# A change to a kernel

A Trainium2 kernel in Tile for eight cores. Each change is traced through the code before it is run; then its result is given, and at the end why.

## The inputs

From the reference program:

~~~python
kernel_name = 'mk_adaln_d1_jaxref_r4_297c4b'
~~~

The reference program's inputs, by name, type and shape, before any split over the cores:

~~~text
L0_attn_hidden_states: bfloat16 [2, 2048, 256]
L0_attn_ln_gamma: bfloat16 [256]
L0_attn_ln_beta: bfloat16 [256]
L0_attn_W_qkv: bfloat16 [768, 256]
L0_attn_b_qkv: bfloat16 [768]
L0_attn_W_out: bfloat16 [256, 256]
L0_attn_b_out: bfloat16 [256]
L0_ffn_gate_w: bfloat16 [8, 256]
L0_ffn_gate_b: bfloat16 [8]
L0_ffn_w1: bfloat16 [8, 256, 256]
L0_ffn_b1: bfloat16 [8, 256]
L0_ffn_w2: bfloat16 [8, 256, 256]
L0_ffn_b2: bfloat16 [8, 256]
L0_ffn_w3: bfloat16 [8, 256, 256]
L0_ffn_b3: bfloat16 [8, 256]
L0_c: bfloat16 [2, 256]
L0_wmod: bfloat16 [256, 1536]
~~~

## The kernel

This version passes the check below.

~~~python
import numpy as np
import concourse.bass as bass
import concourse.tile as tile
from concourse import mybir
from concourse.libnrt import (
    PhysicalAddress,
    get_dma_mask_from_physical,
    logical_to_physical_core_id,
)
from concourse.masks import make_identity
F32 = mybir.dt.float32
BF = mybir.dt.bfloat16
U32 = mybir.dt.uint32
ALU = mybir.AluOpType
ACTF = mybir.ActivationFunctionType
ET = mybir.EngineType
EPS = 1e-5
VW = 17
SLOT = 512 + 2 * 16 * VW
BLOCKS = [(0, 0, 128), (1, 0, 128), (2, 0, 128), (3, 0, 128)]
HALF, POS = (0, 1, 0, 1), (0, 0, 1, 1)
KEYS = [(0, 0), (0, 2), (0, 1), (1, 0), (1, 2), (0, 3), (2, 0), (2, 2), (3, 0), (3, 2)]
KEYS += [(d, t) for d in (1, 2, 3) for t in (1, 3)]
RATE = 0.75
def input_shard_spec():
    return {
        "L0_attn_hidden_states": ("core_a", ("core_b", "hbm"), None),
        "L0_c": ("core_a", None),
    }
def _phys(arm, r):
    chip = arm.logical - arm.logical % 8
    return logical_to_physical_core_id(chip + r, arm.node_id_4, trn_type="TRN2")
def _engines(mask, n, taken=0):
    mine = [e for e in range(16) if (mask & ~taken) >> e & 1][:n]
    assert len(mine) == n
    return sum(1 << e for e in mine)
def kernel(tc, ins, outs):
    nc = tc.nc
    V, S, P, T = nc.vector, nc.scalar, nc.gpsimd, nc.tensor
    g = lambda n: ins["L0_" + n]
    x_d, c_d, wmod_d = g("attn_hidden_states"), g("c"), g("wmod")
    out_d = outs[0]
    nb = len(BLOCKS)
    with (
        tc.sbuf_pool(name="sb", bufs=1) as sb,
        tc.sbuf_pool(name="wk", bufs=2) as wk,
        tc.psum_pool(name="ps", bufs=1) as ps,
    ):
        rot = [6, 7]
        def bank(k, shape, dt=F32, name="bk"):
            return ps.tile(shape, dt, offset=2048 * k, name=name)
        def otile(shape, dt=F32):
            rot.append(rot.pop(0))
            return bank(rot[-1], shape, dt, "o")
        res = sb.tile([128, 4, 256], BF, name="res")
        gbuf = sb.tile([128, 4, 8, 256], BF, name="gbuf")
        rslow = sb.tile([128, 4, 256], BF, name="rslow")
        gslow = sb.tile([128, 4, 8, 256], BF, name="gslow")
        rall = sb.tile([128, 4, 17], F32, name="rall")
        flag = sb.tile([128, 2], BF, name="flag")
        gflag = sb.tile([128, 8, 2], BF, name="gflag")
        ok = sb.tile([1, 1], mybir.dt.int32, name="ok")
        cc = sb.tile([128, 2], BF, name="cc")
        nc.scalar.dma_start(out=cc[:], in_=c_d[0].rearrange("(c p) -> p c", p=128))
        xt = sb.tile([128, 4, 256], BF, name="xt")
        xv = x_d[0].rearrange("(t p) f -> p t f", p=128)
        nc.sync.dma_start(out=xt[:, 0:2], in_=xv[:, 0:2])
        wm = sb.tile([128, 2, 512], BF, name="wm")
        wm2 = sb.tile([128, 2, 1024], BF, name="wm2")
        wmv = wmod_d[:, :].rearrange("(c p) n -> p c n", p=128)
        nc.sync.dma_start(out=wm[:], in_=wmv[:, :, 0:512])
        wqkv = sb.tile([128, 6, 256], BF, name="wqkv")
        wqv = g("attn_W_qkv")[:, :].rearrange("(n p) f -> p n f", p=128)
        nc.sync.dma_start(out=wqkv[:, 0:4], in_=wqv[:, 0:4])
        pcol = sb.tile([128, 10], BF, name="pcol")
        nc.sync.dma_start(out=pcol[:, 0:2], in_=g("attn_ln_gamma")[:].rearrange("(c p) -> p c", p=128))
        nc.sync.dma_start(out=xt[:, 2:4], in_=xv[:, 2:4])
        nc.sync.dma_start(out=wqkv[:, 4:6], in_=wqv[:, 4:6])
        nc.sync.dma_start(out=pcol[:, 2:4], in_=g("attn_ln_beta")[:].rearrange("(c p) -> p c", p=128))
        nc.sync.dma_start(out=pcol[:, 4:10], in_=g("attn_b_qkv")[:].rearrange("(c p) -> p c", p=128))
        tab = np.zeros((128, 14), np.float32)
        par = (np.arange(128) // 16) % 2
        tab[:, 0] = 0.25 * (par == 0)
        tab[:, 1] = 0.25 * (par == 1)
        tab[:, 2:10] = np.arange(8)
        for r in range(4):
            tab[32 * r : 32 * r + 32, 10 + r] = 1.0
        tab_d = nc.inline_tensor(tab)
        ct = sb.tile([128, 14], F32, name="ct")
        nc.sync.dma_start(ct[:], tab_d[:])
        nc.sync.dma_start(out=wm2[:], in_=wmv[:, :, 512:1536])
        wo = sb.tile([128, 2, 256], BF, name="wo")
        nc.sync.dma_start(out=wo[:], in_=g("attn_W_out")[:, :].rearrange("(n p) f -> p n f", p=128))
        rows = sb.tile([24, 256], BF, name="rows")
        nc.sync.dma_start(out=rows[0:8, :], in_=g("ffn_gate_w")[:, :])
        nc.sync.dma_start(out=rows[8:16, :], in_=g("ffn_b1")[:, :])
        nc.sync.dma_start(out=rows[16:24, :], in_=g("ffn_b2")[:, :])
        bo = sb.tile([128, 256], BF, name="bo")
        nc.sync.dma_start(out=bo[:], in_=g("attn_b_out")[:].partition_broadcast(128))
        gateb = sb.tile([128, 8], BF, name="gateb")
        nc.sync.dma_start(out=gateb[:], in_=g("ffn_gate_b")[:].partition_broadcast(128))
        b3 = sb.tile([8, 256], BF, name="b3")
        nc.sync.dma_start(out=b3[:], in_=g("ffn_b3")[:, :])
        w1 = sb.tile([128, 8, 2, 256], BF, name="w1")
        w2 = sb.tile([128, 8, 2, 256], BF, name="w2")
        w3 = sb.tile([128, 8, 2, 256], BF, name="w3")
        order = tc.manual_schedule(engines={ET.PE, ET.Activation, ET.DVE, ET.Pool})
        order.__enter__()
        warm = sb.tile([128, 1], F32, name="warm")
        V.memset(warm[:], 0.0)
        S.activation(warm[:], warm[:], ACTF.Exp)
        negsel = sb.tile([128, 16], F32, name="negsel")
        nhalf = sb.tile([128, 4], F32, name="nhalf")
        V.memset(nhalf[:], -0.5)
        idb = sb.tile([128, 128], BF, name="idb")
        make_identity(nc, idb[:])
        kvs = [[sb.tile([128, SLOT], BF, name=f"kv{d}{x}") for x in "ab"] for d in range(4)]
        def vslot(t):
            return t[:, 512:SLOT].rearrange("p (t h e) -> p t h e", t=2, h=16)
        for x in range(2):
            P.memset(vslot(kvs[0][x])[:, :, :, 16:17], 1.0)
        idf = sb.tile([128, 128], F32, name="idf")
        make_identity(nc, idf[:])
        def rstd(dst, var, sl=slice(0, 128)):
            n = dst.shape[1]
            P.tensor_scalar(dst, var, EPS, None, op0=ALU.add)
            P.tensor_tensor(dst, dst, nhalf[sl, 0:n], op=ALU.pow)
        mv = sb.tile([128, 4, 2], F32, name="mv")
        rs = sb.tile([128, 4], F32, name="rs")
        def ln_stats(dst_mv, src):
            st = wk.tile([128, 6], F32, name="st", bufs=4)
            V.bn_stats(out=st[:], in_=src)
            V.bn_aggr(out=dst_mv, in_=st[:])
        def xhat(t, dst):
            nm = sb.tile([128, 1], F32, name=f"nm{t}")
            P.tensor_scalar(nm[:], mv[:, t, 0:1], rs[:, t : t + 1], -1.0, op0=ALU.mult, op1=ALU.mult)
            S.activation(dst, xt[:, t, :], ACTF.Identity, bias=nm[:], scale=rs[:, t : t + 1])
        ln_stats(mv[:, 0, :], xt[:, 0, :])
        rstd(rs[:, 0:1], mv[:, 0:1, 1])
        ex = sb.tile([128, 2], F32, name="ex")
        S.activation(ex[:], cc[:], ACTF.Exp, scale=-1.0)
        V.tensor_scalar(ex[:], ex[:], 1.0, None, op0=ALU.add)
        V.reciprocal(ex[:], ex[:])
        sbc = sb.tile([128, 2, 2, 128], BF, name="sbc")
        V.tensor_tensor(sbc[:, 0], ex[:].unsqueeze(2).to_broadcast([128, 2, 128]),
                        cc[:].unsqueeze(2).to_broadcast([128, 2, 128]), op=ALU.mult)
        shi = sbc[:, 0, :, 0]
        ln_stats(mv[:, 1, :], xt[:, 1, :])
        rstd(rs[:, 1:2], mv[:, 1:2, 1])
        sa = sb.tile([128, 256], F32, name="sa")
        c1 = sb.tile([128, 256], F32, name="c1")
        pms = [bank(6, [128, 256], name="pm"), bank(7, [128, 256], name="pm")]
        for half in (1, 0):
            for k in range(2):
                T.matmul(pms[half][:], lhsT=sbc[:, 0, k, :], rhs=wm[:, k, half * 256 : half * 256 + 256], start=k == 0, stop=k == 1)
        V.tensor_scalar(c1[:], pms[1][:], 1.0, None, op0=ALU.add)
        S.copy(sa[:], pms[0][:])
        n1 = sb.tile([128, 256], F32, name="n1")
        wT = sb.tile([128, 2, 768], BF, name="wT")
        wTr = sb.tile([128, 2, 512], BF, name="wTr")
        pw = [bank(c, [128, 768], BF, "pw") for c in range(2)]
        for ns in ((0, 1, 2, 3), (4, 5)):
            for c in range(2):
                for n in ns:
                    T.transpose(pw[c][:, n * 128 : n * 128 + 128], wqkv[:, n, c * 128 : c * 128 + 128], idb[:])
        colsa = sb.tile([128, 10], F32, name="colsa")
        def weights():
            V.tensor_copy(colsa[:, 0:2], pcol[:, 0:2])
            for c in range(2):
                S.activation(wT[:, c, :], pw[c][:], ACTF.Copy, scale=colsa[:, c : c + 1])
        def raw():
            V.tensor_copy(colsa[:, 2:10], pcol[:, 2:10])
            for c in range(2):
                S.copy(wTr[:, c, 0:256], pw[c][:, 0:256])
        h = sb.tile([128, 4, 256], F32, name="h")
        ys = sb.tile([128, 4, 256], BF, name="ys")
        xnT = sb.tile([128, 2, 4, 128], BF, name="xnT")
        qp = sb.tile([128, 2, 4, 2, 128], BF, name="qp")
        qz = [sb.tile([128, 4, 2, 2, 128], BF, name=f"qz{t}") for t in range(4)]
        bqc = sb.tile([128, 2], F32, name="bqc")
        mv2s, rs2s = {}, {}
        tmps = {}
        def stats_a(t):
            tmps[t] = tmp = wk.tile([128, 256], F32, name="tmp")
            V.scalar_tensor_tensor(tmp[:], xt[:, t, :], mv[:, t, 0:1], c1[:], op0=ALU.subtract, op1=ALU.mult)
        def stats(t):
            V.scalar_tensor_tensor(h[:, t, :], tmps[t][:], rs[:, t : t + 1], sa[:], op0=ALU.mult, op1=ALU.add)
        def stats2(t):
            mv2s[t] = mv2 = wk.tile([128, 2], F32, name="mv2", bufs=4)
            rs2s[t] = rs2 = wk.tile([128, 1], F32, name="rs2", bufs=4)
            ln_stats(mv2[:], h[:, t, :])
            V.tensor_scalar(rs2[:], mv2[:, 1:2], EPS, None, op0=ALU.add)
            P.tensor_tensor(rs2[:], rs2[:], nhalf[:, 0:1], op=ALU.pow)
        def norm2(t):
            V.tensor_scalar(ys[:, t, :], h[:, t, :], mv2s[t][:, 0:1], rs2s[t][:], op0=ALU.subtract, op1=ALU.mult)
        turned = {}
        def turn(t):
            turned[t] = pt = bank(2 if t == 0 else 7, [128, 256], BF, "pt")
            for c in range(2):
                T.transpose(pt[:, c * 128 : c * 128 + 128], ys[:, t, c * 128 : c * 128 + 128], idb[:])
        def x_evac(t):
            V.tensor_copy(xnT[:, :, t, :], turned[t][:].rearrange("p (c q) -> p c q", c=2))
        def q_mm(t, pq):
            for n in range(2):
                for c in range(2):
                    T.matmul(pq[:, n * 128 : n * 128 + 128], lhsT=wT[:, c, n * 128 : n * 128 + 128],
                             rhs=xnT[:, c, t, :], start=c == 0, stop=c == 1)
        def q_evac(t, pq):
            for n in range(2):
                V.scalar_tensor_tensor(
                    qp[:, n, t], pq[:, n * 128 : n * 128 + 128].unsqueeze(1).to_broadcast([128, 2, 128]),
                    bqc[:, n : n + 1], ct[:, 0:2].unsqueeze(2).to_broadcast([128, 2, 128]),
                    op0=ALU.add, op1=ALU.mult)
        pkvs = {}
        def proj(t):
            if t == 0:
                pkvs["q"] = pq = bank(4, [128, 256], name="pq")
                q_mm(0, pq[:])
            if t == 0:
                pk, pv = bank(3, [128, 256], name="pk")[:], bank(5, [128, 256], name="pv")[:]
            else:
                pkv = bank((0, 5, 6, 6)[t], [128, 512], name="pkv")
                pk, pv = pkv[:, 0:256], pkv[:, 256:512]
            pkvs[t] = pk, pv
            for n in range(2):
                for c in range(2):
                    T.matmul(pk[:, n * 128 : n * 128 + 128], lhsT=wT[:, c, 256 + n * 128 : 384 + n * 128],
                             rhs=xnT[:, c, t, :], start=c == 0, stop=c == 1)
            for c in range(2):
                T.matmul(pv, lhsT=xnT[:, c, t, :], rhs=wT[:, c, 512:768], start=c == 0, stop=c == 1)
        def k_evac(t):
            (S.copy if t == 0 else V.tensor_copy)(kvs[0][HALF[t]][:, 0:512].rearrange("p (n q) -> p n q", n=2)[:, :, POS[t] * 128 : POS[t] * 128 + 128],
                          pkvs[t][0].rearrange("p (n q) -> p n q", n=2))
        def v_evac(t):
            (S.copy if t < 1 else V.tensor_copy)(
                vslot(kvs[0][HALF[t]])[:, POS[t], :, 0:16], pkvs[t][1].rearrange("p (h d) -> p h d", h=16))
        cctx = tc.collective(replica_groups=[list(range(8))], shared_outs=[k[:] for ks in kvs[1:] for k in ks] + [gbuf[:], gslow[:], gflag[:]], sems=9 + nb)
        cx = cctx.__enter__()
        def send(x):
            for arm in tc.SwitchCoreId([ET.Pool]):
                me = arm.logical % 8
                taken = 0
                for d in range(1, 4):
                    ph = _phys(arm, me ^ d)
                    m = _engines(get_dma_mask_from_physical(arm.pa.phys, ph), 5, taken)
                    taken |= m
                    pa = PhysicalAddress.from_phys(ph)
                    cx.remote_dma_fused([bass.RemoteDMATransfer(
                        dma_engine_mask=m, srcs=[kvs[0][x][:]],
                        dsts=[bass.Dst(kvs[d][x][:], rid=pa.rid, pnc=pa.pnc, write_sem=cx.sems[3 * x + d - 1].sem)])])
            for d in range(3):
                cx.wait_inc(cx.sems[3 * x + d], 5, acquire=[kvs[d + 1][x][:]])
        def slot(kt):
            d, t = KEYS[kt]
            return kvs[d][HALF[t]][:]
        def kpos(kt):
            return POS[KEYS[kt][1]]
        def kslot(n, kt):
            o = n * 256 + kpos(kt) * 128
            return slot(kt)[:, o : o + 128]
        cols = sb.tile([128, 2, 24], F32, name="cols")
        ga = sb.tile([128, 256], F32, name="ga")
        gb = sb.tile([128, 256], F32, name="gb")
        gbb = sb.tile([128, 256], BF, name="gbb")
        modc = sb.tile([128, 4], F32, name="modc")
        woT = sb.tile([128, 2, 256], BF, name="woT")
        boe = sb.tile([128, 256], F32, name="boe")
        base = sb.tile([128, 4, 256], F32, name="base")
        wtmp = sb.tile([128, 4, 2, 2, 32], BF, name="wtmp")
        ind = sb.tile([8, 8, 128], BF, name="ind")
        ones = sb.tile([128, 128], BF, name="ones")
        def setup():
            for w, nm in ((w1, "ffn_w1"), (w2, "ffn_w2"), (w3, "ffn_w3")):
                P.tensor_copy(w[0:1, 0, 0, 0:1], kvs[1][1][0:1, 0:1])
                nc.sync.dma_start(out=w[:], in_=g(nm)[:, :, :].rearrange("e (c p) o -> p e c o", p=128))
            sf = sb.tile([128, 2], F32, name="sf")
            V.tensor_tensor(sf[:], ex[:], cc[:], op=ALU.mult)
            V.tensor_tensor(sbc[:, 1], sf[:].unsqueeze(2).to_broadcast([128, 2, 128]), sbc[:, 0], op=ALU.subtract)
            for t in range(4):
                if t:
                    pq = otile([128, 256])
                    q_mm(t, pq[:])
                    q_evac(t, pq[:])
                    yield 0.8, -9
                for r in range(4):
                    V.tensor_scalar(qz[t][:, r], qp[:, :, t], ct[:, 10 + r : 11 + r], None, op0=ALU.mult)
                spread.add(t)
                yield 0.8, -9
            pm2 = otile([128, 2, 256])
            for i, off in enumerate((0, 768)):
                for k in range(4):
                    T.matmul(pm2[:, i], lhsT=sbc[:, k // 2, k % 2, :], rhs=wm2[:, k % 2, off : off + 256], start=k == 0, stop=k == 3)
            src = wk.tile([128, 2, 256], F32, name="gsrc", bufs=1)
            V.tensor_copy(src[:], pm2[:])
            sg = wk.tile([128, 2, 256], F32, name="sg", bufs=1)
            V.tensor_scalar(sg[:], src[:], 0.0, 2.0, op0=ALU.is_ge, op1=ALU.mult)
            V.tensor_scalar(sg[:], sg[:], -1.0, None, op0=ALU.add)
            V.scalar_tensor_tensor(src[:], src[:], -1.0, src[:], op0=ALU.mult, op1=ALU.max)
            for i, dst in enumerate((ga, gb)):
                V.scalar_tensor_tensor(dst[:], src[:, i], 0.25, sg[:, i], op0=ALU.max, op1=ALU.mult)
            yield 1.2, 0.3
            pv = otile([128, 2, 256], BF)
            for c in range(2):
                for n in range(2):
                    T.transpose(pv[:, c, n * 128 : n * 128 + 128], wqkv[:, 4 + n, c * 128 : c * 128 + 128], idb[:])
            V.tensor_copy(wTr[:, :, 256:512], pv[:])
            yield 1.2, 0.3
            woN = sb.tile([128, 2, 256], BF, name="woN")
            pw = otile([128, 2, 256], BF)
            for c in range(2):
                for n in range(2):
                    T.transpose(pw[:, c, n * 128 : n * 128 + 128], wo[:, n, c * 128 : c * 128 + 128], idb[:])
            V.tensor_copy(woN[:], pw[:])
            for i in range(4):
                V.tensor_copy(wtmp[:, i], wo[:, i % 2, :].rearrange("o (t r e) -> o r t e", t=2, r=4)[:, 2 * (i // 2) : 2 * (i // 2) + 2])
            yield 1.2, 0.3
            pbv = otile([128, 2])
            for n in range(2):
                for c in range(2):
                    T.matmul(pbv[:, n : n + 1], lhsT=wTr[:, c, 256 + n * 128 : 384 + n * 128], rhs=pcol[:, 2 + c : 3 + c],
                             start=c == 0, stop=c == 1)
            bvc = sb.tile([128, 2], F32, name="bvc")
            V.tensor_tensor(bvc[:], pbv[:], colsa[:, 8:10], op=ALU.add)
            bvb = sb.tile([128, 2, 128], BF, name="bvb")
            V.tensor_copy(bvb[:], bvc[:].unsqueeze(2).to_broadcast([128, 2, 128]))
            yield 0.6, -9
            pb = otile([128, 256])
            for c in range(2):
                T.matmul(pb[:], lhsT=bvb[:, c, :], rhs=woN[:, c, :], start=c == 0, stop=c == 1)
            V.tensor_tensor(boe[:], pb[:], bo[:], op=ALU.add)
            for t in range(4):
                P.tensor_tensor(base[:, t, :], h[:, t, :], boe[:], op=ALU.add)
                P.tensor_tensor(base[:, t, :], base[:, t, :], ga[:], op=ALU.mult)
                P.tensor_tensor(base[:, t, :], base[:, t, :], xt[:, t, :], op=ALU.add)
            yield 0.6, -9
            pw = otile([128, 2, 256], BF)
            for c in range(2):
                for n in range(2):
                    T.transpose(pw[:, c, n * 128 : n * 128 + 128], wtmp[:, 2 * c + n].rearrange("p a b c -> p (a b c)"), idb[:])
            V.tensor_tensor(woT[:], pw[:], ga[:].unsqueeze(1).to_broadcast([128, 2, 256]), op=ALU.mult)
            yield 0.6, -9
            pt = otile([128, 2, 24], BF)
            for c in range(2):
                T.transpose(pt[:, c, :], rows[:, c * 128 : c * 128 + 128], idb[0:24, 0:24])
            V.tensor_copy(cols[:], pt[:])
            yield 0.6, -9
            pc = otile([128, 4])
            for j in range(4):
                off = 256 + 128 * j
                for k in range(2):
                    T.matmul(pc[:, j : j + 1], lhsT=wm2[:, k, off : off + 128], rhs=shi[:, k : k + 1], start=k == 0, stop=k == 1)
            V.tensor_copy(modc[:, 0:2], pc[:, 0:2])
            V.tensor_scalar(modc[:, 2:4], pc[:, 2:4], 1.0, None, op0=ALU.add)
            V.tensor_copy(gbb[:], gb[:])
            V.tensor_copy(ind[:], idb[0:8, 0:8].unsqueeze(2).to_broadcast([8, 8, 128]))
            V.memset(ones[:], 1.0)
            V.tensor_tensor(b3[:], b3[:], gbb[0:8], op=ALU.mult)
            yield 0.6, -9
            for e in range(8):
                V.tensor_tensor(w3[:, e], w3[:, e], gbb[:].unsqueeze(1).to_broadcast([128, 2, 256]), op=ALU.mult)
                yield 0.6, -9
        sent = []
        def flush_out(b):
            blk, p0, nq = BLOCKS[b]
            od = out_d[:, :, :].rearrange("a (r b p) f -> b p (a r) f", r=4, p=128)
            nc.sync.dma_start(out=od[blk][p0 : p0 + nq], in_=gbuf[p0 : p0 + nq, blk])
        tail = []
        def finish(b):
            if slow:
                return
            blk, p0, nq = BLOCKS[b]
            sl = slice(p0, p0 + nq)
            if b == nb - 1:
                for k in range(2):
                    hs = slice(64 * k, 64 * k + 64)
                    inc = cx.remote_dma_broadcast_einops(
                        gbuf[hs, blk], res[hs, blk, :], remote_sem=cx.sems[(6 + b, 8 + nb)[k]], repeat="R p f -> S p R f")
                    cx.wait_inc(cx.sems[(6 + b, 8 + nb)[k]], inc, acquire=[gbuf[hs, blk]])
                flush_out(b - 1)
                return
            sent.append(cx.remote_dma_broadcast_einops(
                gbuf[sl, blk], res[sl, blk, :], remote_sem=cx.sems[6 + b], repeat="R p f -> S p R f"))
            if b:
                flush_out(b - 1)
            cx.wait_inc(cx.sems[6 + b], sent[b], acquire=[gbuf[sl, blk]])
        slow = []
        gated = set()
        def guard():
            cl = wk.tile([128, 68], F32, name="cl", bufs=1)
            flat = rall[:].rearrange("p a b -> p (a b)")
            c2 = wk.tile([128, 68], F32, name="c2", bufs=1)
            P.tensor_scalar(cl[:], flat, 1e-33, None, op0=ALU.is_ge)
            P.tensor_scalar(c2[:], flat, 1e30, None, op0=ALU.is_le)
            P.tensor_tensor(c2[:], cl[:], c2[:], op=ALU.mult)
            return c2
        def guard2(c2):
            V.tensor_reduce(flag[:, 0:1], c2[:], axis=mybir.AxisListType.X, op=ALU.min)
            P.tensor_copy(flag[:, 1:2], flag[:, 0:1])
            fsent = cx.remote_dma_broadcast_einops(
                gflag[:], flag[:], remote_sem=cx.sems[6 + nb], repeat="R p f -> S p R f")
            cx.wait_inc(cx.sems[6 + nb], fsent, acquire=[gflag[:]])
        def verdict():
            pf = otile([1, 16])
            T.matmul(pf[:], lhsT=ones[:, 0:1], rhs=gflag[:].rearrange("p a b -> p (a b)"), start=True, stop=True)
            return pf
        def verdict2(pf):
            okf = wk.tile([1, 1], F32, name="okf", bufs=1)
            V.tensor_reduce(okf[:], pf[:], axis=mybir.AxisListType.X, op=ALU.min)
            V.tensor_scalar(ok[:], okf[:], 127.5, None, op0=ALU.is_ge)
        def redo():
            slow.append(True)
            V.tensor_scalar(negsel[:], idb[:, 0:16], -1.0, None, op0=ALU.mult)
            V.tensor_tensor(negsel[:], negsel[:], idb[:, 16:32], op=ALU.subtract)
            nonlocal ctx
            for b, (t, p0, nq) in enumerate(BLOCKS):
                ctx = bank(5, [128, 512], name="ctx")
                V.memset(ctx[:], 0.0)
                sl = slice(p0, p0 + nq)
                m = wk.tile([128, 16], F32, name="rowmax")
                part = wk.tile([128, 8], F32, name="part")
                for hd in range(16):
                    n, r, par_ = hd // 8, hd % 8 // 2, hd % 2
                    for s in range(8):
                        sp = bank(s % 4, [128, 256], name="smax")
                        T.matmul(sp[sl], lhsT=qz[t][:, r, n, par_, sl], rhs=kvs[s // 2][s % 2][:, n * 256 : n * 256 + 256],
                                 start=True, stop=True)
                        V.tensor_reduce(part[sl, s : s + 1], sp[sl], axis=mybir.AxisListType.X, op=ALU.max)
                    V.tensor_reduce(m[sl, hd : hd + 1], part[sl], axis=mybir.AxisListType.X, op=ALU.max)
                mp = wk.tile([128, 128], BF, name="mparts")
                V.memset(mp[:], 0.0)
                V.tensor_copy(mp[sl, 0:16], m[sl])
                V.tensor_tensor(m[sl], m[sl], mp[sl, 0:16], op=ALU.subtract)
                V.tensor_copy(mp[sl, 16:32], m[sl])
                mt = otile([128, 128], BF)
                T.transpose(mt[:], mp[:], idb[:])
                mz = wm2[:].rearrange("p a (b c) -> p (a b) c", c=128)
                for hd in range(16):
                    V.tensor_scalar(mz[:, hd, 0:nq], mt[:, sl], negsel[:, hd : hd + 1], None, op0=ALU.mult)
                for kt in range(16):
                    pts = []
                    for r in range(4):
                        sp = bank(r, [128, 4 * nq], name="sslow")
                        for n in range(2):
                            T.matmul(sp[:, n * 2 * nq : (n + 1) * 2 * nq].rearrange("p (a q) -> p a q", a=2),
                                     lhsT=kslot(n, kt), rhs=qz[t][:, r, n, :, sl], start=True, stop=False)
                            T.matmul(sp[:, n * 2 * nq : (n + 1) * 2 * nq].rearrange("p (a q) -> p a q", a=2),
                                     lhsT=ones[:], rhs=mz[:, 8 * n + 2 * r : 8 * n + 2 * r + 2, 0:nq], start=False, stop=True)
                        pt = wk.tile([128, 1536], BF, name="pt", bufs=6)
                        S.activation(pt[:, 0 : 4 * nq], sp[:], ACTF.Exp)
                        pts.append(pt)
                    for r in range(4):
                        for ii in range(4):
                            hd = 8 * (ii // 2) + 2 * r + ii % 2
                            T.matmul(ctx[32 * ii : 32 * ii + VW, r * nq : r * nq + nq],
                                     lhsT=vslot(slot(kt))[:, kpos(kt), hd, :], rhs=pts[r][:, ii * nq : ii * nq + nq],
                                     start=kt == 0 and r == 0, stop=kt == 15, skip_group_check=True)
                for _ in post(b):
                    pass
                for _ in side.pop():
                    pass
            inc = 0
            for blk in range(4):
                inc += cx.remote_dma_broadcast_einops(
                    gslow[:, blk], rslow[:, blk, :], remote_sem=cx.sems[7 + nb], repeat="R p f -> S p R f")
            cx.wait_inc(cx.sems[7 + nb], inc, acquire=[gslow[:]])
            od = out_d[:, :, :].rearrange("a (r b p) f -> b p (a r) f", r=4, p=128)
            for blk in range(4):
                nc.sync.dma_start(out=od[blk], in_=gslow[:, blk])
        kept, early = [], []
        def keep(n):
            if tail and not slow:
                if not kept:
                    kept.append(bank(2, [128, 512], name="keep"))
                for _ in range(n):
                    T.matmul(kept[0][:], lhsT=idb[:], rhs=w1[:, 0].rearrange("p a b -> p (a b)"),
                             start=True, stop=True)
        def post(b):
            blk, p0, nq = BLOCKS[b]
            sl = slice(p0, p0 + nq)
            cT = early[0] if early and not slow else wk.tile([128, 4, 128], BF, name="cT")
            r0 = 2 if early and not slow else 0
            src = ctx[:, 0 : 4 * nq].rearrange("p (r q) -> p r q", r=4)
            V.tensor_copy(cT[:, r0:, 0:nq], src[:, r0:])
            keep(3)
            yield 0.6, 0.1
            tp = otile([128, 16, 32], BF)
            for r in range(4):
                T.transpose(tp[sl, 4 * r : 4 * r + 4, :].rearrange("p a b -> p (a b)"), cT[:, r, 0:nq], idb[:])
            rden = rall[:, blk, 0:16]
            V.reciprocal(rden[sl], tp[sl, :, 16])
            cn = wk.tile([128, 16, 16], BF, name="cn")
            V.tensor_tensor(cn[sl], tp[sl, :, 0:16], rden[sl].unsqueeze(2).to_broadcast([nq, 16, 16]), op=ALU.mult)
            keep(4)
            yield 0.6, 0.2
            tp2 = otile([128, 2, 128], BF)
            cnf = cn[sl].rearrange("p a b -> p (a b)")
            for c in range(2):
                T.transpose(tp2[:, c, 0:nq], cnf[:, c * 128 : c * 128 + 128], idb[sl, sl])
            cnT = wk.tile([128, 2, 128], BF, name="cnT")
            V.tensor_copy(cnT[:, :, 0:nq], tp2[:, :, 0:nq])
            keep(2)
            yield 0.2, 0.2
            ao = otile([128, 256])
            for c in range(2):
                T.matmul(ao[sl], lhsT=cnT[:, c, 0:nq], rhs=woT[:, c, :], start=c == 0, stop=c == 1)
            x1 = wk.tile([128, 256], F32, name="x1", bufs=4)
            V.tensor_tensor(x1[sl], ao[sl], base[sl, blk, :], op=ALU.add)
            mv = wk.tile([128, 2], F32, name="mvp")
            st = wk.tile([128, 6], F32, name="stp")
            V.bn_stats(out=st[sl], in_=x1[sl])
            V.bn_aggr(out=mv[sl], in_=st[sl])
            rs = rall[:, blk, 16:17]
            V.tensor_scalar(rs[sl], mv[sl, 1:2], EPS, None, op0=ALU.add)
            P.tensor_tensor(rs[sl], rs[sl], nhalf[sl, 0:1], op=ALU.pow)
            yield 0.9, 1.9
            keep(8)
            if b == nb - 1 and not slow:
                c2 = guard()
            z = wk.tile([128, 256], F32, name="z")
            V.tensor_scalar(z[sl], x1[sl], mv[sl, 0:1], rs[sl], op0=ALU.subtract, op1=ALU.mult)
            h2f = wk.tile([128, 2, 128], F32, name="h2f")
            h2 = wk.tile([128, 2, 128], BF, name="h2", bufs=4)
            zts = []
            for c in range(2):
                zt = otile([128, 128])
                T.transpose(zt[:, 0:nq], z[sl, c * 128 : c * 128 + 128], idf[sl, sl])
                if tail and not slow:
                    zts.append(zt)
                    if c:
                        S.activation(h2[:, 1, :], zt[:], ACTF.Identity, scale=modc[:, 3:4], bias=modc[:, 1:2])
                    else:
                        V.tensor_scalar(h2[:, 0, :], zt[:], modc[:, 2:3], modc[:, 0:1], op0=ALU.mult, op1=ALU.add)
                else:
                    V.tensor_scalar(h2f[:, c, 0:nq], zt[:, 0:nq], modc[:, 2 + c : 3 + c], modc[:, c : c + 1],
                                    op0=ALU.mult, op1=ALU.add)
            if zts:
                for c in range(2):
                    V.tensor_scalar(h2f[:, c, :], zts[c][:], modc[:, 2 + c : 3 + c], modc[:, c : c + 1],
                                    op0=ALU.mult, op1=ALU.add)
            else:
                V.tensor_copy(h2[:, :, 0:nq], h2f[:, :, 0:nq])
            cw = wk.tile([128, 8], F32, name="cw", bufs=4)
            cwT = wk.tile([8, 128], BF, name="cwT", bufs=4)
            def gate_a():
                lgp = otile([128, 8])
                for c in range(2):
                    T.matmul(lgp[sl], lhsT=h2f[:, c, 0:nq], rhs=cols[:, c, 0:8], start=c == 0, stop=c == 1)
                lg = wk.tile([128, 8], F32, name="lg")
                V.tensor_tensor(lg[sl], lgp[sl], gateb[sl], op=ALU.add)
                mx = wk.tile([128, 8], F32, name="mx")
                V.max(out=mx[sl], in_=lg[sl])
                ix = wk.tile([128, 8], U32, name="ix")
                V.max_index(out=ix[sl], in_max=mx[sl], in_values=lg[sl])
                ixf = wk.tile([128, 2], F32, name="ixf")
                V.tensor_copy(ixf[sl], ix[sl, 0:2])
                nm = wk.tile([128, 1], F32, name="nm")
                V.tensor_scalar(nm[sl], mx[sl, 0:1], -1.0, None, op0=ALU.mult)
                return lg, nm, ixf
            def gate_b(lg, nm, ixf):
                pe = wk.tile([128, 8], F32, name="pe")
                den = wk.tile([128, 1], F32, name="den")
                S.activation(pe[sl], lg[sl], ACTF.Exp, bias=nm[sl], accum_out=den[sl])
                return pe, den, ixf
            def gate2(pe, den, ixf):
                V.reciprocal(den[sl], den[sl])
                m2 = wk.tile([128, 8], F32, name="m2")
                P.tensor_scalar(cw[sl], ct[sl, 2:10], ixf[sl, 0:1], pe[sl, 0:1], op0=ALU.is_equal, op1=ALU.mult)
                P.tensor_scalar(m2[sl], ct[sl, 2:10], ixf[sl, 1:2], pe[sl, 1:2], op0=ALU.is_equal, op1=ALU.mult)
                cwb = wk.tile([128, 8], BF, name="cwb")
                P.tensor_tensor(cw[sl], cw[sl], m2[sl], op=ALU.add)
                P.tensor_scalar(cw[sl], cw[sl], den[sl], None, op0=ALU.mult)
                P.tensor_copy(cwb[sl], cw[sl])
                return cwb
            def bias3(cwb):
                cwp = otile([8, 128], BF)
                T.transpose(cwp[:, 0:nq], cwb[sl], idb[sl, sl])
                (S.copy if tail and not slow else V.tensor_copy)(cwT[:, 0:nq], cwp[:, 0:nq])
            if tail:
                side.append(ffn(b, h2, x1, cw, cwT))
            yield 1.2, 0.7
            ga_ = gate_a()
            if not tail:
                side.append(ffn(b, h2, x1, cw, cwT))
                ready[side[-1]] = max(clock["dve"], clock["t"] + 0.3) + 0.5
            yield 0.7, 0.5
            gt = gate_b(*ga_)
            yield 0.1, 0.6
            cwb = gate2(*gt)
            if b == nb - 1 and not slow:
                guard2(c2)
            yield 0.1, 1.0
            for _ in range(6 if tail and not slow else 0):
                yield 0, 0
            bias3(cwb)
            keep(2)
            gated.add((bool(slow), b))
            yield 0.2, 0
        def ffn(b, h2, x1, cw, cwT):
            blk, p0, nq = BLOCKS[b]
            sl = slice(p0, p0 + nq)
            acc = wk.tile([128, 256], F32, name="acc", bufs=2)
            ep = 256 // nq
            count = [0]
            def layer(p, w, src, bcol):
                po = otile([128, ep, 2, nq])
                for j in range(ep):
                    for o in range(2):
                        for c in range(2):
                            T.matmul(po[:, j, o, :], lhsT=w[:, p * ep + j, c, o * 128 : o * 128 + 128],
                                     rhs=src(j)[:, c, 0:nq], start=c == 0, stop=c == 1)
                dst = wk.tile([128, ep, 2, nq], BF, name="hid", bufs=6)
                count[0] += 1
                for j in range(ep):
                    for o in range(2):
                        bias = cols[:, o, bcol + p * ep + j : bcol + p * ep + j + 1]
                        if tail and count[0] % 2:
                            S.activation(dst[:, j, o, :], po[:, j, o, :], ACTF.Relu, bias=bias)
                        else:
                            V.tensor_scalar(dst[:, j, o, :], po[:, j, o, :], bias, 0.0, op0=ALU.add, op1=ALU.max)
                return dst
            def layer3(e, srcs):
                po = otile([128, 2, 256])
                for j in range(2):
                    for c in range(2):
                        T.matmul(po[sl, j], lhsT=srcs[j][:, c, :], rhs=w3[:, e + j, c, :], start=c == 0, stop=c == 1)
                for j in range(2):
                    dst = (rslow if slow else res)[sl, blk, :] if e + j == 7 else acc[sl]
                    V.scalar_tensor_tensor(dst, po[sl, j], cw[sl, e + j : e + j + 1], acc[sl], op0=ALU.mult, op1=ALU.add)
            h1, hh2 = {}, {}
            np_ = 8 // ep
            if tail and not slow and b == nb - 1:
                for p in range(np_):
                    h1[p] = layer(p, w1, lambda j: h2[:], 8)
                    yield 0, 0
                for p in range(4):
                    hh2[p] = layer(p, w2, lambda j: h1[p][:, j], 16)
                    yield 0, 0
                while (bool(slow), b) not in gated:
                    yield 0, 0
                cwbc = wk.tile([128, 8, 128], BF, name="cwbc", bufs=1)
                for k in range(2):
                    pcw = otile([128, 4, 128])
                    for e in range(4):
                        T.matmul(pcw[:, e], lhsT=ind[:, 4 * k + e, :], rhs=cwT[:], start=True, stop=True)
                    S.copy(cwbc[:, 4 * k : 4 * k + 4], pcw[:])
                keep(2)
                pz = bank(5, [128, 256], name="pz")
                T.matmul(pz[:], lhsT=cwT[:], rhs=b3[:], start=True, stop=False)
                for p in range(np_):
                    hs = wk.tile([128, 2, 2, 128], BF, name="hs", bufs=4)
                    V.tensor_tensor(hs[:], hh2[p][:], cwbc[:, 2 * p : 2 * p + 2].unsqueeze(2).to_broadcast([128, 2, 2, 128]), op=ALU.mult)
                    if p == 0:
                        pf = verdict()
                    elif p == 3:
                        verdict2(pf)
                    for j in range(2):
                        for c in range(2):
                            T.matmul(pz[:], lhsT=hs[:, j, c, :], rhs=w3[:, 2 * p + j, c, :], start=False,
                                     stop=(p, j, c) == (3, 1, 1))
                V.tensor_tensor(res[:, blk, :], pz[:], x1[:], op=ALU.add)
                finish(b)
                return
            for p in range(np_ + 2):
                if p < np_:
                    h1[p] = layer(p, w1, lambda j: h2[:], 8)
                    yield 1.04, -9
                if 1 <= p < np_ + 1:
                    hh2[p - 1] = layer(p - 1, w2, lambda j: h1[p - 1][:, j], 16)
                    yield 1.04, -9
                while p == 2 and (bool(slow), b) not in gated:
                    yield 0, -9
                if p == 2:
                    pz = otile([128, 256])
                    T.matmul(pz[sl], lhsT=cwT[:, 0:nq], rhs=b3[:], start=True, stop=True)
                    V.tensor_tensor(acc[sl], pz[sl], x1[sl], op=ALU.add)
                    yield 0.5, -9
                if 2 <= p:
                    for k in range(0, ep, 2):
                        layer3((p - 2) * ep + k, [hh2[p - 2][:, k], hh2[p - 2][:, k + 1]])
                        yield 0.9, -9
                    if b == nb - 1 and not slow and p == 3:
                        verdict()
            finish(b)
        jobs = []
        for b, (t, p0, nq) in enumerate(BLOCKS):
            w = 128 // nq
            jobs += [(b, tuple(range(kt, kt + w)), r) for kt in range(0, 16, w) for r in range(4)]
        units = []
        for b in range(nb):
            mine = [j for j in jobs if j[0] == b]
            while mine:
                n = 2 if len(units) % 2 or len(mine) in (2, 4) else 3
                units.append(mine[:n])
                mine = mine[n:]
        spread = set()
        side, chain = [setup()], []
        def qk(u, js, dense):
            sp = bank(3 * (u % 2), [128, 1024 if u % 2 else 1536], name="sp")
            cur = [[] for _ in js]
            for jj, (b, kts, r) in enumerate(js):
                t, p0, nq = BLOCKS[b]
                for k, kt in enumerate(kts):
                    for n in range(2):
                        o = jj * 512 + k * 4 * nq + n * 2 * nq
                        dst = sp[:, o : o + 2 * nq].rearrange("p (a q) -> p a q", a=2)
                        if dense and t in spread:
                            cur[jj].append((dst, kslot(n, kt), qz[t][:, r, n, :, p0 : p0 + nq]))
                        else:
                            cur[jj].append((dst, kslot(n, kt)[32 * r : 32 * r + 32, :],
                                            qp[32 * r : 32 * r + 32, n, t, :, p0 : p0 + nq]))
            for m in range(max(len(c) for c in cur)):
                for c in cur:
                    if m < len(c):
                        T.matmul(c[m][0], lhsT=c[m][1], rhs=c[m][2], start=True, stop=True)
            return sp
        def pvm(js, pt):
            for jj, (b, kts, r) in enumerate(js):
                t, p0, nq = BLOCKS[b]
                for k, kt in enumerate(kts):
                    for ii in range(4):
                        hd = 8 * (ii // 2) + 2 * r + ii % 2
                        o = jj * 512 + k * 4 * nq + ii * nq
                        T.matmul(ctx[32 * ii : 32 * ii + VW, r * nq : r * nq + nq],
                                 lhsT=vslot(slot(kt))[:, kpos(kt), hd, :], rhs=pt[:, o : o + nq],
                                 start=kt == 0 and r == 0, stop=kt == 15, skip_group_check=True)
                if kts[-1] == 15 and r == 3:
                    gen = post(b)
                    chain.append(gen)
                    advance(gen, chain)
                    return True
        ready, clock = {}, {"t": 0.0, "dve": 0.0}
        def advance(gen, queue):
            print("STEP", round(clock["t"],2), round(clock["dve"],2), gen.__name__, gen.gi_frame.f_locals.get("b"), clock.get("u"))
            w = next(gen, None)
            if w is None:
                queue.remove(gen)
                return False
            cost, lat = w
            clock["dve"] = max(clock["dve"], clock["t"] + 0.3) + cost
            ready[gen] = clock["dve"] + lat
            return True
        clock["c"] = 0.0
        def chain_step():
            if chain and ready.get(chain[0], 0) <= clock["t"]:
                advance(chain[0], chain)
        def ffn_active():
            return side and side[0].__name__ == "ffn" and ready.get(side[0], 0) <= clock["t"]
        def step(u):
            chain_step()
            setting = side and side[0].__name__ == "setup"
            clock["c"] = min(clock["c"] + (1.0 if setting or u >= 84 else RATE), 2.0)
            if side and ready.get(side[0], 0) <= clock["t"] and clock["c"] >= 1.0:
                clock["c"] -= 1.0
                if not advance(side[0], side) and side:
                    advance(side[0], side)
        pend = []
        def unit(u):
            clock["u"] = u
            js = units[u]
            dense = (u > 7 and u % 2 == 1) or (u > 7 and not ffn_active() and (u % 4 == 0 or u > 98))
            sp = qk(u, js, dense)
            pt = wk.tile([128, 1536], BF, name="pt", bufs=6)
            n = 512 * len(js)
            S.activation(pt[:, 0:n], sp[:, 0:n], ACTF.Exp)
            if u > 3:
                chain_step()
            if u % 2 == 0 and u > 4:
                while len(pend) > 1:
                    if pvm(*pend.pop(0)):
                        break
                clock["t"] += 0.6
            if u > 3:
                step(u)
            clock["t"] += 0.44 * n / 512 + 0.05 - (0.6 if u % 2 == 0 and u > 4 else 0)
            pend.append((js, pt))
        pb0 = bank(7, [128, 2], name="pb0")
        idt = bank(6, [128, 512], name="idt")
        def idle(n):
            for _ in range(n):
                T.matmul(idt[:], lhsT=idb[:], rhs=wm[:, 0, :], start=True, stop=True)
        stats_a(0)
        weights()
        stats(0)
        stats2(0)
        xhat(1, n1[:])
        raw()
        ln_stats(mv[:, 2, :], xt[:, 2, :])
        rstd(rs[:, 2:3], mv[:, 2:3, 1])
        norm2(0)
        P.tensor_tensor(n1[:], n1[:], c1[:], op=ALU.mult)
        P.tensor_tensor(h[:, 1, :], n1[:], sa[:], op=ALU.add)
        idle(6)
        turn(0)
        ln_stats(mv[:, 3, :], xt[:, 3, :])
        x_evac(0)
        for n in range(2):
            for c in range(2):
                T.matmul(pb0[:, n : n + 1], lhsT=wTr[:, c, n * 128 : n * 128 + 128], rhs=pcol[:, 2 + c : 3 + c],
                         start=c == 0, stop=c == 1)
        proj(0)
        stats_a(2)
        stats(2)
        stats2(2)
        rstd(rs[:, 3:4], mv[:, 3:4, 1])
        V.tensor_tensor(bqc[:], pb0[:], colsa[:, 4:6], op=ALU.add)
        q_evac(0, pkvs["q"][:])
        k_evac(0)
        v_evac(0)
        idle(3)
        unit(0)
        norm2(2)
        turn(2)
        stats2(1)
        x_evac(2)
        proj(2)
        stats_a(3)
        norm2(1)
        turn(1)
        k_evac(2)
        unit(1)
        stats(3)
        x_evac(1)
        v_evac(2)
        stats2(3)
        send(0)
        proj(1)
        unit(2)
        k_evac(1)
        norm2(3)
        turn(3)
        v_evac(1)
        unit(3)
        x_evac(3)
        proj(3)
        k_evac(3)
        v_evac(3)
        send(1)
        ctx = bank(5, [128, 512], name="ctx")
        V.memset(ctx[:], 0.0)
        for u in range(4, len(units)):
            unit(u)
        rot[:] = [6, 7, 0, 1, 3, 4]
        print("TAILSIDE", len(chain), len(side), clock)
        tail.append(True)
        for p in pend[:-1]:
            pvm(*p)
        assert all(r > 1 for _, _, r in pend[-1][0])
        early.append(wk.tile([128, 4, 128], BF, name="cT"))
        V.tensor_copy(early[0][:, 0:2], ctx[:, 0:256].rearrange("p (r q) -> p r q", r=2))
        keep(3)
        pvm(*pend[-1])
        while chain or side:
            for queue in (chain, side):
                for gen in queue[:2] if queue is chain else queue[:1]:
                    advance(gen, queue)
        order.__exit__(None, None, None)
        okv = nc.values_load(ok[0:1, 0:1], min_val=0, max_val=1)
        with tc.If(okv == 0) as cmp:
            redo()
        with cmp.Else():
            od = out_d[:, :, :].rearrange("a (r b p) f -> b p (a r) f", r=4, p=128)
            for k, eng in enumerate((nc.sync, nc.scalar)):
                hs = slice(64 * k, 64 * k + 64)
                eng.dma_start(out=od[3][hs], in_=gbuf[hs, 3])
        cctx.__exit__(None, None, None)
~~~

## The check

Each version is built for the chip and then run in the instruction-level simulator with its race detector on. The run must end, and the outputs must be finite and agree with the reference within bounds. A version can fail by a data race, a semaphore race, a deadlock, NaN or inf, wrong values, a read of memory that it has not written, or a refusal by the build. The simulator fills memory that was never written with NaN and refuses most reads of bytes that still belong to an earlier tile. Tile gives a tile its slot at its first write; tiles of one tag take their slots in the order in which the code first writes them, while other ready work may be reordered; a deadlock over slots is found when the kernel is built.

## Change 1, to the kernel above

~~~diff
--- before.py
+++ after.py
@@ -18,9 +18,9 @@
 VW = 17
 SLOT = 512 + 2 * 16 * VW
 BLOCKS = [(0, 0, 128), (1, 0, 128), (2, 0, 128), (3, 0, 128)]
-HALF, POS = (0, 1, 0, 1), (0, 0, 1, 1)
-KEYS = [(0, 0), (0, 2), (0, 1), (1, 0), (1, 2), (0, 3), (2, 0), (2, 2), (3, 0), (3, 2)]
-KEYS += [(d, t) for d in (1, 2, 3) for t in (1, 3)]
+HALF, POS = (0, 0, 1, 1), (0, 1, 0, 1)
+KEYS = [(0, 0), (0, 1), (0, 2), (0, 3)]
+KEYS += [(d, t) for x in (0, 2) for d in (1, 2, 3) for t in (x, x + 1)]
 RATE = 0.75
 def input_shard_spec():
     return {
@@ -689,7 +689,7 @@
         for b in range(nb):
             mine = [j for j in jobs if j[0] == b]
             while mine:
-                n = 2 if len(units) % 2 or len(mine) in (2, 4) else 3
+                n = 2 if len(units) % 2 or not units or len(mine) in (2, 4) else 3
                 units.append(mine[:n])
                 mine = mine[n:]
         spread = set()
@@ -762,14 +762,14 @@
             pt = wk.tile([128, 1536], BF, name="pt", bufs=6)
             n = 512 * len(js)
             S.activation(pt[:, 0:n], sp[:, 0:n], ACTF.Exp)
-            if u > 3:
+            if u > 4:
                 chain_step()
             if u % 2 == 0 and u > 4:
                 while len(pend) > 1:
                     if pvm(*pend.pop(0)):
                         break
                 clock["t"] += 0.6
-            if u > 3:
+            if u > 4:
                 step(u)
             clock["t"] += 0.44 * n / 512 + 0.05 - (0.6 if u % 2 == 0 and u > 4 else 0)
             pend.append((js, pt))
@@ -798,38 +798,38 @@
                 T.matmul(pb0[:, n : n + 1], lhsT=wTr[:, c, n * 128 : n * 128 + 128], rhs=pcol[:, 2 + c : 3 + c],
                          start=c == 0, stop=c == 1)
         proj(0)
-        stats_a(2)
-        stats(2)
-        stats2(2)
-        rstd(rs[:, 3:4], mv[:, 3:4, 1])
         V.tensor_tensor(bqc[:], pb0[:], colsa[:, 4:6], op=ALU.add)
         q_evac(0, pkvs["q"][:])
         k_evac(0)
         v_evac(0)
-        idle(3)
+        stats2(1)
+        rstd(rs[:, 3:4], mv[:, 3:4, 1])
+        stats_a(2)
         unit(0)
+        unit(1)
+        norm2(1)
+        turn(1)
+        stats(2)
+        x_evac(1)
+        proj(1)
+        stats2(2)
+        k_evac(1)
+        unit(2)
+        v_evac(1)
+        send(0)
+        stats_a(3)
         norm2(2)
         turn(2)
-        stats2(1)
+        stats(3)
         x_evac(2)
         proj(2)
-        stats_a(3)
-        norm2(1)
-        turn(1)
+        stats2(3)
         k_evac(2)
-        unit(1)
-        stats(3)
-        x_evac(1)
+        unit(3)
         v_evac(2)
-        stats2(3)
-        send(0)
-        proj(1)
-        unit(2)
-        k_evac(1)
+        unit(4)
         norm2(3)
         turn(3)
-        v_evac(1)
-        unit(3)
         x_evac(3)
         proj(3)
         k_evac(3)
@@ -837,7 +837,7 @@
         send(1)
         ctx = bank(5, [128, 512], name="ctx")
         V.memset(ctx[:], 0.0)
-        for u in range(4, len(units)):
+        for u in range(5, len(units)):
             unit(u)
         rot[:] = [6, 7, 0, 1, 3, 4]
         print("TAILSIDE", len(chain), len(side), clock)
~~~

### Trace

1. Hunks in order.
 - `HALF, POS`: tile t maps to buffer `kvs[0][HALF[t]]` at position `POS[t]`. Tiles 0,1 now go to half 0 and 2,3 to half 1. `KEYS` is reordered.
 - Unit builder: unit 0 takes 2 jobs instead of 3 (its `sp` covers banks 0-2, tag `pt`).
 - `unit`: `chain_step` and `step` start at u=5 instead of 4.
 - Opening sequence: reorders stats, norm, turn (bank 7), proj (banks 5, 6), evacuations, units 0-4 and `send(0)`. It drops `idle(3)`, and unit 4 now precedes `turn(3)`.
 - The main loop starts at 5.

2. Is `KEYS` still a complete set? The first four are (0,0),(0,1),(0,2),(0,3). For x=0 come (1,0),(1,1),(2,0),(2,1),(3,0),(3,1), and for x=2 (1,2),(1,3) through (3,3). That is 16 distinct pairs. K and V are both found through `slot(kt)` and `kpos(kt)`, so score and value agree, and softmax sums do not depend on key order. `redo` reads all of `kvs[s // 2][s % 2]` for its maximum, which is also order-free.

3. Unit sizes. Block 0 has 64 jobs: units 0 and 1 take 2+2, leaving 60, then twelve pairs 3+2 take exactly 60. At the end `len(mine)` is 5 on an even unit, takes 3, then 2. That is 26 units, as before (twelve pairs, then 2+2). Blocks 1-3 start on an even index and have 26 units each, 104 in all. The last unit holds kt=15, r=2,3, so `assert all(r > 1 ...)` holds.

4. Which keys does each early unit read?
 - u0: kt0 r0,r1. u1: kt0 r2,r3. u2: kt1 r0-r2. u3: kt1 r3, kt2 r0. u4: kt2 r1-r3. u5: kt3 r0,r1. u6: kt3 r2,r3, kt4 r0.
 - kt1 is tile 1: `k_evac(1)` stands just before `unit(2)`. kt2 is tile 2: `k_evac(2)` stands before `unit(3)`. kt3: `k_evac(3)` stands before the loop. kt4 is (1,0), half 0, acquired in `send(0)`.
 - V is first read by `pvm` at u=6, after all four `v_evac` calls.
 Every read finds its bytes written.

5. Does `send(0)` send a full half? `srcs=[kvs[0][x][:]]` needs 512 K columns and both V positions. `k_evac(0)` and `k_evac(1)` write POS 0 and 1 for both n. `v_evac(0)` and `v_evac(1)` write elements 0-15, and the initial `P.memset` writes element 16. `send(0)` follows `v_evac(1)`. Half 1 gets tiles 2 and 3 before `send(1)`. No later line writes half 0 locally, so no source is overwritten during a transfer.

6. `stats2(3)` used to precede `send(0)`; now its `P.tensor_tensor(rs2...)` follows the send. Suppose `cx.wait_inc` holds Pool until peers write: can cores wait on each other in a cycle? Each core issues its three transfers before its `wait_inc` calls, and those transfers read only tiles 0 and 1, whose Pool inputs were issued earlier. Every core's `send(0)` can therefore finish without the pow of tile 3. After the wait come the pow, `norm2(3)`, `turn(3)`, `proj(3)`, `send(1)`. There is delay but no cycle. Semaphores 0-2 serve x=0 and 3-5 serve x=1, still 5 increments each.

7. PSUM banks in the opening.
 - Bank 7: `pb0` is read by the `bqc` add before `turn(1)`; `x_evac(1)` precedes `turn(2)`; `x_evac(2)` precedes `turn(3)`; `x_evac(3)` precedes the first `otile`.
 - Bank 5: pv of tile 0 is copied by `v_evac(0)` before `proj(1)`; `v_evac(1)` precedes the `ctx` memset.
 - Bank 6: `idle(6)` writes precede `proj(2)`; `v_evac(2)` precedes `proj(3)`; `v_evac(3)` precedes any `otile`.
 - Banks 3,4: `q_evac(0)` and `k_evac(0)` precede `unit(1)`.
 - Banks 0-2: `weights`, `raw` and `x_evac(0)` precede `unit(0)`.
 Each previous reader stands earlier in the code, so each slot can be freed.

8. Unit 0 writes two 512-column pieces of a 1536-column `sp`. The Exp reads `sp[:, 0:n]` with n=1024, and `pvm` reads offsets below 1024. The unwritten third is not read. The Trainium skill's PSUM page says different row tiles may not access one bank at once: each job has its own bank and one r, so different r values meet only in different banks.

9. Is `pt` with `bufs=6` deadlocked at u=6? Units 0-5 fill six slots, and unit 6's Exp needs unit 0's slot. PE's next work after qk(6) is `pvm` of unit 0, which needs only Exp 0; qk(6) itself needs Exp 4's read of banks 0-2. All lie before Exp 6 on ScalarE, so PE reaches the release. `pend` then drops to unit 5.

10. Vector and Pool order in the opening. `stats2(1)` reads h[:,1], written by Pool before. `rstd(rs[:, 3:4])` follows `ln_stats(mv[:, 3, :])` and precedes `stats(3)`. `stats_a(2)` is before `stats(2)`, and `stats_a(3)` takes a `tmp` slot already freed by `stats(0)`. `norm2(1)`, `norm2(2)` and `norm2(3)` each follow their `stats2`; `mv2` and `rs2` have four slots for four uses. `proj(t)` follows `x_evac(t)` each time. No use precedes its producer.

11. Does setup, now one unit later, finish before its readers? Yields 1-7 come at u=5..11. Yield 8 at u=12 sets ready 1.8 ahead; u=13 is only 0.77 on, u=14 is 2.3 on. So yields 9 and 10 fall at u=14 and 16, 11 at u=18, woT (13) at 20, cols and modc (14, 15) at 21 and 22, and w3 scaling ends near u=30-31. Block 1 first reads `qp` tile 1 at u=26, written by u=6. `post(0)` starts when unit 25 is popped at u=28, after woT, base and modc. `ffn(0)` would wait behind setup in `side[0]`. Dense reads are guarded by `t in spread`.

12. The first setup step at u=5 reads `kvs[1][1]` after `send(1)` acquired it, and setup uses banks 6 and 7 only after step 7's evacuations. Skipping the step at u=4 is needed because unit 4 now precedes `send(1)`, and `u > 4` gives that.

13. Weighing: no fault was found. The riskiest access is `send(0)` reading the regrouped half 0, closed by `v_evac(1)` directly before it; next is Pool's pow after the remote wait, closed by transfers that need only tiles 0 and 1. The forecast is that the version passes.

Verdict before the run: it passes the check (chance of passing: 90 in 100).

### Result

The version passed the check.

## Why change 1 passed

A near version read memory that it had not written, or went out of bounds:

~~~text
concourse.bass_interp.WorkerFailure: Worker process crashed during simulation: 4 (exit code 1)
Worker 4 raised RuntimeError: Attempt to read data for sbuf tensor kv1b_161 (id: 36) accessed memory that's uninitialized
~~~

From that version to this one:

~~~diff
--- before.py
+++ after.py
@@ -763,5 +763,5 @@
             n = 512 * len(js)
             S.activation(pt[:, 0:n], sp[:, 0:n], ACTF.Exp)
-            if u > 3:
+            if u > 4:
                 chain_step()
             if u % 2 == 0 and u > 4:
@@ -770,5 +770,5 @@
                         break
                 clock["t"] += 0.6
-            if u > 3:
+            if u > 4:
                 step(u)
             clock["t"] += 0.44 * n / 512 + 0.05 - (0.6 if u % 2 == 0 and u > 4 else 0)
~~~

The delicate place is the first setup step. It runs `P.tensor_copy(w[0:1, 0, 0, 0:1], kvs[1][1][0:1, 0:1])`, and `kvs[1][1]` is the tile named `kv1b`, which only a peer's half-1 transfer fills.

The code gives the order. Change 1 puts `unit(4)` before `turn(3)`, `proj(3)` and `send(1)`. With `if u > 4:` before `step(u)`, setup starts at u=5, in the loop after `send(1)`, so the copy follows `cx.wait_inc(... acquire=[kvs[d + 1][x][:]])`. A settled fact of the tools supplies the rule: that call only declares a coming count, and of this core's reads and writes of the acquired buffer only the later ones wait for it.

The near version has `if u > 3:`. At u=4 the credit becomes 1.0, setup is ready, and the copy is placed ahead of `send(1)`, so nothing makes it wait for the peer. The message says so: a read of `kv1b_161` that is uninitialized.

The kernel before change 1 also had `u > 3`, but there its loop over units 4 and up came after `send(1)`. The first `u > 3` guard, on `chain_step`, is inert at u=4, since `chain` is still empty.

On a chip. No chip run of this version is shown, and a pass in the simulator leaves that open.

The trace in hindsight. The forecast was right, and step 12 decided it: setup's read of `kvs[1][1]` must follow `send(1)`, "and `u > 4` gives that". Step 6 supposes that `cx.wait_inc` holds Pool and from that draws "After the wait come the pow" and "There is delay"; the supposition is false, and step 13 repeats it as fact with "Pool's pow after the remote wait": the printed `wait_inc` calls execute nothing and hold no engine, so they give Pool no remote wait there. Step 6's finding of no cycle stands. Step 1 is wrong in "tag `pt`": the PSUM tile is named `sp`, and `pt` is the SBUF tile that Exp writes. Step 9 is wrong that `pvm` of unit 0 "needs only Exp 0": it also needs `v_evac(0)` and the `ctx` memset, but both stand earlier in the code and neither waits on Exp 6, so its finding of no deadlock stands. Step 13 ranked `send(0)` as the riskiest access; the near run shows that the half-1 read of step 12 was the one at stake. The 26 units per block, the `pt` slots and setup's yields at u=5 to 11, 12, 14, 16, 18 and 20 recount correctly. The pass settles the doubts on slots, at the build, and on key order, in the simulator.

To carry over. When a unit of interleaved work is moved ahead of a remote receive, check which side work that unit's step starts, and that every read of a peer-filled buffer still stands after the `wait_inc` that acquires it.
